# Mamba block with residual LayerNorm, then a gated feed-forward network

A Trainium2 kernel in raw Bass, and a series of changes to it. Each change is traced through the code, then its result is given.

The first stage walks 16 tiles of 512 tokens and runs 64 scan groups per tile on VectorE. ScalarE writes each group's decay into one of three PSUM banks, VectorE and GpSimd form the input products in `db`, and each step of four groups leaves its states in one of three slots of `h`. GpSimd multiplies those slots by `c_rows`, TensorE folds them into `p_y`, and most projections share the two banks of `p_mm` by slot tables. Ordering between engines is by semaphores, most with targets `t.count(per_tile, n)` that run on over the tiles, several of them started with a credit such as `SAVED0` or `HC0`. A second stage applies the gated feed-forward layers, in a split float32r branch or a float32 branch chosen by `flag`.

## The inputs

The reference program's inputs, by name, type and shape:

~~~text
L0_attn_hidden_states: float32 [4, 2048, 256]
L0_attn_in_proj_w: float32 [1024, 256]
L0_attn_conv_w: float32 [512, 4]
L0_attn_conv_b: float32 [512]
L0_attn_x_proj_w: float32 [96, 512]
L0_attn_dt_proj_w: float32 [512, 64]
L0_attn_dt_proj_b: float32 [512]
L0_attn_A_log: float32 [512, 16]
L0_attn_D_param: float32 [512]
L0_attn_out_proj_w: float32 [256, 512]
L0_ffn_w1_w: float32 [1024, 256]
L0_ffn_w1_s: float32 [1024]
L0_ffn_w2_w: float32 [1024, 256]
L0_ffn_w2_s: float32 [1024]
L0_ffn_h1_w: float32 [1024, 1024]
L0_ffn_h1_s: float32 [1024]
L0_ffn_h2_w: float32 [1024, 1024]
L0_ffn_h2_s: float32 [1024]
L0_ffn_w3_w: float32 [256, 1024]
L0_ffn_w3_s: float32 [256]
~~~

## The kernel

This version passes the check below. Parts that the changes do not touch are left out, as marked.

~~~python
import concourse.bass as bass
from concourse import mybir
from contextlib import ExitStack
import numpy as np
F32 = mybir.dt.float32
F32R = mybir.dt.float32r
BF16 = mybir.dt.bfloat16
I32 = mybir.dt.int32
ALU = mybir.AluOpType
ACT = mybir.ActivationFunctionType
P = 128
BATCH, SEQ, DM = 4, 2048, 256
DI, NS, DTR, TAPS = 512, 16, 64, 4
DH = 1024
NT = 512
TILES_B = SEQ // NT
TILES = BATCH * TILES_B
KM, KI, KH = DM // P, DI // P, DH // P
SUB = NT // P
GD, GN = 32, 4
QN = NS // GN
JC = P // GD
NK = KI * QN
NG = NK * JC
GC = QN * JC
HSTEPS, DBSTEPS, HCSTEPS = 3, 2, 2
QV = QN - 1
EPS = 1e-5
EXP_LN = "natural_log_exp_and_others"
RSQRT_SEED = float(0x5F3759DF)
class Tile:
    def __init__(self, b, tt):
        self.b, self.tt = b, tt
    def count(self, per_tile, n):
        return self.b * (self.OF_STEP * per_tile) + (self.tt * per_tile + n)
    def following(self):
        if self.tt + 1 < self.OF_STEP:
            return type(self)(self.b, self.tt + 1)
        return type(self)(self.b + 1, 0)
class SeqTile(Tile):
    OF_STEP = TILES_B
    def number(self):
        return self.b * TILES_B + self.tt if isinstance(self.b, int) else None
class PairTile(Tile):
    OF_STEP = 2
def exists(t):
    return t.number() is None or 0 <= t.number() < TILES
def is_first(t):
    return t.number() == 0
BEFORE = SeqTile(0, -1)
OPENING = SeqTile(0, 0)
SECOND = SeqTile(0, 1)
LAST_ROW = [SeqTile(BATCH - 1, tt) for tt in range(TILES_B)]
PAST = SeqTile(BATCH, 0)
OFF = 24
CONV_SLOTS = range(0, KI * TAPS)
SILU_U_SLOT = 17
XD_SLOTS = range(18, 18 + KI)
DT_SLOTS = (26, 42, 58, 10)
Z_SLOTS = range(29, 29 + KI * KM)
ROWS_SLOTS = (38, 40, 42, 46, 50)
ROWS = len(ROWS_SLOTS)
X_SLOTS = (43, 44, 45, 45, 47, 48, 49, 49)
ROWS_OF = (QN, QV, QN + 1, QN + 2, QN + 3)
ROWS_BANK, X_BANK = (1, 0, 1, 0, 1), (0, 1, 1, 0)
FOLD_AFTER = 10
SKIP_AFTER, GATE_AFTER = GC - JC + FOLD_AFTER + 1, GC - JC + FOLD_AFTER + 3
SILU_Z_SLOT = 53
OUT_SLOTS = {50: ((0, 0, 2),), 51: ((1, 0, 2),), 52: ((0, 3, 3), (1, 3, 3)), 54: ((2, 0, 3),), 55: ((3, 0, 3),)}
SUM_SLOTS = (53, 54, 56, 57)
EXP_LEAD = 2
DECAY_BANK = [g % 3 if g < NG - 1 else 1 for g in range(NG)]
H_SLOT = [k % HSTEPS if k < NK - 1 else 1 for k in range(NK)]
def holder_before(places, n):
    for back in range(1, len(places)):
        if places[(n - back) % len(places)] == places[n]:
            return n - back
def at_group(t, n):
    return (t, n) if n < NG else (t.following(), n - NG)
def dt_places(t, i, offset):
    for c in range(KI):
        if i == (DT_SLOTS[c] + offset) % NG:
            wraps = DT_SLOTS[c] + offset >= NG
            yield (t if c == KI - 1 or wraps else t.following()), c
def mamba_stage(nc, sems, xT, x, in_wT, conv_w, conv_b, xp_wT, dt_wT, dt_b, A_log, D_param, out_wT,
                fold, spread, ident, x1):
    ctx = ExitStack()
    with ctx:
        def sb(name, shape, dt=F32):
            return ctx.enter_context(nc.sbuf_tensor(name, shape, dt))
        def sem(name):
            return sems.enter_context(nc.semaphore(name))
        w_in = sb("w_in", [P, KM, 2 * DI])
        w_xp = sb("w_xp", [P, KI, DTR + 2 * NS])
        w_out = sb("w_out", [P, KI, DM])
        w_conv = sb("w_conv", [P, KI, TAPS, P])
        fold_w = sb("fold_w", [P, GD])
        w_dt = sb("w_dt", [DTR, DI])
        w_spread = sb("w_spread", [P, 2 * QN, P], F32R)
# ... lines 100 to 103 left out
        dpar = sb("dpar", [P, KI])
        a_neg = sb("a_neg", [P, NG])
        zeros = sb("zeros", [P, KI * (TAPS - 1)])
        xT_sb = sb("xT_sb", [P, KM, NT])
# ... lines 108 to 128 left out
        bank = [ctx.enter_context(nc.psum_tensor(f"bank{i}", [P, NT], F32)) for i in range(8)]
        p_mm, p_dt, p_b, p_y, decays = bank[0:2], bank[2], bank[3], bank[4], bank[5:8]
        weights_in = sem("weights_in")
        zeroed = sem("zeroed")
        a_exp = sem("a_exp")
        consts = sem("consts")
        xT_in, x_in, x1_out = sem("xT_in"), sem("x_in"), sem("x1_out")
        x_mm, z_mm, conv_mm, xd_mm, rows_mm, dt_mm, out_mm = (
            sem(s) for s in ("x_mm", "z_mm", "conv_mm", "xd_mm", "rows_mm", "dt_mm", "out_mm"))
        x_sb, z_sb, conv_sb, xd_sb, xd_lo, rows_sb, dt_sb, out_sb = (
            sem(s) for s in ("x_sb", "z_sb", "conv_sb", "xd_sb", "xd_lo", "rows_sb", "dt_sb", "out_sb"))
        halo, silu_u, silu_z = sem("halo"), sem("silu_u"), sem("silu_z")
        sp_act = sem("sp_act")
        sp_dve = sem("sp_dve")
        delta, du = sem("delta"), sem("du")
        d_in = [sem("d_in0"), sem("d_in1")]
        du_in = [sem("du_in0"), sem("du_in1")]
        b_bc = sem("b_bc")
        decay = sem("decay")
        db_dve, db_pool = sem("db_dve"), sem("db_pool")
        scanned = sem("scanned")
        saved = sem("saved")
        hc_done = sem("hc_done")
        folded = sem("folded")
        y_sb, gated = sem("y_sb"), sem("gated")
        ln_dve, ln_act, ln_pool, ln_out = sem("ln_dve"), sem("ln_act"), sem("ln_pool"), sem("ln_out")
        waited = sem("waited")
        N_NEWTON = 7
        DECAY0, SCANNED0, SAVED0, HC0, FOLDED0, DVE0, POOL0, OUT0 = 2 * GC, 2 * JC, NK, QN, HCSTEPS, 2 * QV, 2, SUB + 1
        COPIES = 16 * JC * GN
        block = ctx.enter_context(nc.Block())
        WEIGHTS = 12
        @block.sync
        def _(sp):
            for dst, src in (
                (w_in[:], in_wT.rearrange("(k p) e -> p k e", p=P)),
                (w_xp[:], xp_wT.rearrange("(k p) e -> p k e", p=P)),
                (w_dt[:], dt_wT),
                (w_out[:], out_wT.rearrange("(k p) e -> p k e", p=P)),
                (taps[:], conv_w.rearrange("(k p) w -> p k w", p=P)),
                (cb[:], conv_b),
                (dtb[:], dt_b),
                (dpar[:], D_param),
                (a_neg[:], A_log),
                (fold_w[:], fold),
                (db[:, 0, 0:2, :].rearrange("p a t -> p (a t)")[DTR:P], spread),
                (db[:, 1, 0, 0:P], ident),
            ):
                sp.dma_start(dst, src).then_inc(weights_in, 16)
            def load_xT(t):
                sp.dma_start(xT_sb[:], xT[t.b, :, t.tt * NT:(t.tt + 1) * NT]
                             .rearrange("(k p) t -> p k t", p=P)).then_inc(xT_in, 16)
            def copy_d(t, c):
                sp.wait_ge(delta, t.count(KI, c + 1))
                sp.sem_inc(waited, 1)
                sp.wait_ge(decay, t.count(NG, GC * (c - 1) + DECAY0))
                for j in range(JC):
                    for nn in range(GN):
                        sp.dma_start(d_bc[c % 2][nn * GD:(nn + 1) * GD, j, :],
                                     sp_r[c % 2][j * GD:(j + 1) * GD, :]).then_inc(d_in[c % 2], 16)
            def copy_du(t, c):
                sp.wait_ge(du, t.count(KI, c + 1))
                sp.sem_inc(waited, 1)
                sp.wait_ge(db_dve, t.count(KI * QV, QV * (c - 1) + DVE0))
                sp.sem_inc(waited, 1)
                sp.wait_ge(db_pool, t.count(KI, c - 1 + POOL0))
                for j in range(JC):
                    for nn in range(GN):
                        sp.dma_start(du_bc[c % 2][nn * GD:(nn + 1) * GD, j, :],
                                     sp_w[c % 2][j * GD:(j + 1) * GD, :]).then_inc(du_in[c % 2], 16)
            def copies(t, c):
                copy_d(t, c)
                copy_du(t, c)
            def load_next(t):
                sp.wait_ge(x_mm, t.count(KI, KI))
                sp.sem_inc(waited, 1)
                sp.wait_ge(z_mm, t.count(KI, KI))
                sp.sem_inc(waited, 1)
                load_xT(t.following())
            load_xT(OPENING)
            copies(OPENING, 0)
            load_next(OPENING)
            copies(OPENING, 1)
            copies(OPENING, 2)
            def tile(t):
                nxt = t.following()
                rows = slice(t.tt * NT, (t.tt + 1) * NT)
                sp.wait_ge(out_sb, t.count(SUB, OUT0))
                sp.sem_inc(waited, 1)
                sp.dma_start(x_nat[:], x[t.b, rows, :].rearrange("(s p) c -> p s c", p=P)).then_inc(x_in, 16)
                copies(t, 3)
                if exists(nxt):
                    copies(nxt, 0)
                if exists(nxt.following()):
                    load_next(nxt)
# ... lines 224 to 226 left out
                sp.wait_ge(ln_out, t.count(SUB, 2 * SUB))
                sp.sem_inc(waited, 1)
                sp.dma_start(x1[t.b, rows, :].rearrange("(s p) c -> p s c", p=P), res[:]).then_inc(x1_out, 16)
            with sp.Fori(0, BATCH - 1) as b:
                for tt in range(TILES_B):
# ... lines 232 to 236 left out
        def _(pe):
# ... lines 238 to 252 left out
            def z_product(t, j, k):
                if k == 0:
                    if j >= 2:
                        pe.wait_ge(z_sb, t.count(KI, j - 1))
                    elif j == 1:
                        pe.wait_ge(xd_sb, t.count(2, 2))
                        pe.wait_ge(xd_lo, t.count(1, 1))
                last = pe.matmul(p_mm[(1 + j) % 2][:], w_in[:, k, DI + j * P:DI + (j + 1) * P], xT_sb[:, k, :],
                                 start=k == 0, stop=k == KM - 1)
                if k == KM - 1:
                    last.then_inc(z_mm, 1)
# ... lines 264 to 292 left out
            def step_sizes(t, c):
                pe.wait_ge(xd_sb, t.count(2, 2))
                if not (is_first(t) and c == 0):
                    pe.wait_ge(sp_dve, t.count(2 * KI, 2 * c))
                pe.matmul(p_dt[:], w_dt[:, c * P:(c + 1) * P], xd[:], start=True, stop=True).then_inc(dt_mm, 1)
            def rows(t, r):
                nxt = t.following()
                if r < 2:
                    pe.wait_ge(xd_lo, t.count(1, 1))
                    pe.wait_ge(z_sb, t.count(KI, 3 + r))
                else:
                    pe.wait_ge(rows_sb, t.count(ROWS, 2 if r == 2 else r))
                    if r > 2 and exists(nxt):
                        pe.wait_ge(x_sb, nxt.count(KI, 1 if r == 3 else 3))
                spread_rows(p_mm[ROWS_BANK[r]], t, ROWS_OF[r], rows_mm)
            def spread_rows(dst, t, which, done):
                pe.matmul(dst[:], spread_w[:, which, :], bc[t.tt % 2][DTR:P, :], start=True, stop=True).then_inc(done, 1)
            def early(t, i):
                for use, slot in enumerate(X_SLOTS):
                    if i == slot:
                        x_product(t, *divmod(use, KM))
            def spread_b(t, k):
                c, q = divmod(k, QN)
                if k == 0:
                    pe.wait_ge(xd_lo, t.count(1, 1))
                pe.wait_ge(db_dve, t.count(KI * QV, QV * c + q + DVE0))
                spread_rows(p_b, t, q, b_bc)
            def fold_step(t, k):
                c, q = divmod(k, QN)
                if q == 0:
                    pe.wait_ge(y_sb, t.count(KI, c + 1))
                pe.wait_ge(hc_done, t.count(NK, k + 1 + HC0))
                for j in range(JC):
                    last = pe.matmul(p_y[GD * j:GD * j + GD, :], fold_w[:], hc[:, k % HCSTEPS, j, :],
                                     start=q == 0, stop=q == QN - 1, tile_position=(0, GD * j))
                last.then_inc(folded, 1)
# ... lines 329 to 377 left out
        def _(act):
# ... lines 379 to 384 left out
            def front(t, i):
# ... lines 386 to 407 left out
                elif i - 1 in ROWS_SLOTS:
# ... lines 409 to 413 left out
                    else:
                        q = ROWS_OF[r] - QN
                        act.wait_ge(hc_done, t.count(NK, q - QN + 1 + HC0))
                        dst = c_rows[:, q, :]
                    act.activation(dst, p_mm[ROWS_BANK[r]][:], ACT.Copy).then_inc(rows_sb, 1)
            def softplus(t, c, step):
                k, x_ps = c % 2, p_dt
                n = t.count(4 * KI, 4 * c)
                if step == 1:
                    act.wait_ge(dt_mm, t.count(KI, c + 1))
                    if not (is_first(t) and c == 0):
                        act.wait_ge(delta, t.count(KI, c))
                    act.activation(sp_e[:], x_ps[:], ACT.Abs, bias=dtb[:, c:c + 1]).then_inc(sp_act, 1)
                    act.wait_ge(sp_act, n + 1)
                    act.activation(sp_e[:], sp_e[:], ACT.Exp, scale=-1.0).then_inc(sp_act, 1)
                elif step == 2:
                    if not is_first(t) or c > 1:
                        act.wait_ge(d_in[k], t.count(2 * COPIES, COPIES * (c // 2)))
                        act.wait_ge(du, t.count(KI, c - 1))
                    act.activation(sp_r[k][:], x_ps[:], ACT.Relu, bias=dtb[:, c:c + 1]).then_inc(dt_sb, 1)
                    if not is_first(t) or c > 1:
                        act.wait_ge(du_in[k], t.count(2 * COPIES, COPIES * (c // 2)))
                    act.wait_ge(sp_act, n + 2)
                    act.activation(sp_w[k][:], sp_e[:], ACT.Identity, bias=1.0).then_inc(sp_act, 1)
                elif step == 3:
                    act.wait_ge(dt_sb, t.count(KI, c + 1))
                    act.activation(x_ps[:], sp_e[:], ACT.Ln, bias=1.0).then_inc(sp_act, 1)
            def early(t, i):
                if i == X_SLOTS[0]:
                    if t.tt == 0:
                        if not is_first(t):
                            act.wait_ge(conv_mm, SeqTile(t.b, -1).count(KI, KI))
                        act.activation(xb[:, :, 0:TAPS - 1],
                                       zeros[:].rearrange("p (k w) -> p k w", k=KI),
                                       ACT.Copy).then_inc(halo, 1)
                    else:
                        act.wait_ge(conv_mm, SeqTile(t.b, t.tt - 1).count(KI, KI))
                        act.wait_ge(x_sb, SeqTile(t.b, t.tt - 1).count(KI, KI))
                        act.activation(xb[:, :, 0:TAPS - 1], xb[:, :, NT:NT + TAPS - 1],
                                       ACT.Copy).then_inc(halo, 1)
                for j in range(KI):
                    if i == X_SLOTS[KM * j + KM - 1] + 1:
                        act.wait_ge(halo, t.count(1, 1))
                        act.wait_ge(x_mm, t.count(KI, j + 1))
                        act.activation(xb[:, j, TAPS - 1:], p_mm[X_BANK[j]][:], ACT.Copy).then_inc(x_sb, 1)
            def decay_of(t, g):
                c, j = g // GC, g % JC
                if g % GC == 0:
                    act.wait_ge(d_in[c % 2], t.count(2 * COPIES, COPIES * (c // 2 + 1)))
                act.wait_ge(scanned, t.count(NG, holder_before(DECAY_BANK, g) + 1 + SCANNED0))
                act.activation(decays[DECAY_BANK[g]][:], d_bc[c % 2][:, j, :], ACT.Exp,
                               scale=a_neg[:, g:g + 1]).then_inc(decay, 1)
            def save(t, k):
                act.wait_ge(scanned, t.count(NG, JC * (k + 1) + SCANNED0))
                src = (zeros[:, 0:JC] if t.tt == TILES_B - 1 else
                       h[:, H_SLOT[k], :, NT - 1:NT].rearrange("p a b -> p (a b)"))
                act.activation(state[:, JC * k:JC * (k + 1)], src, ACT.Copy).then_inc(saved, 1)
            def norm(t, i):
                if i == 7:
                    act.wait_ge(ln_dve, t.count(2 * SUB, 2 * SUB))
                    act.activation(var4[:], mv[:, :, 1:2].rearrange("p a b -> p (a b)"), ACT.Ln,
                                   bias=eps_col[:]).then_inc(ln_act, 1)
                    act.wait_ge(ln_act, t.count(2, 1))
                    act.activation(y4[:], var4[:], ACT.Exp, scale=-0.5).then_inc(ln_act, 1)
                elif i == 11:
                    act.wait_ge(ln_pool, t.count(N_NEWTON, N_NEWTON))
                    for s in range(SUB):
                        act.activation(res[:, s, :], res[:, s, :], ACT.Identity, scale=y4[:, s:s + 1],
                                       bias=nb4[:, s:s + 1]).then_inc(ln_out, 1)
            for i in range(X_SLOTS[0], X_SLOTS[-1] + 2):
                early(OPENING, i)
            def tile(t):
                nxt = t.following()
                for i in range(NG):
                    n = OFF + i
                    now, g = at_group(t, n + EXP_LEAD)
                    if exists(now):
# ... lines 491 to 512 left out
                norm(PAST, i)
        @block.gpsimd
        def _(pool):
            pool.memset(zeros[:], 0.0).then_inc(zeroed, 1)
            pool.sem_inc(hc_done, HC0)
            pool.sem_inc(db_pool, POOL0)
            def times_c(t, k):
                q = k % QN
                pool.wait_ge(scanned, t.count(NG, JC * (k + 1) + SCANNED0))
                if k < QN:
                    pool.wait_ge(rows_sb, t.count(ROWS, q + 2 if q else 1))
                pool.wait_ge(folded, t.count(NK, k - HCSTEPS + 1 + FOLDED0))
                pool.tensor_tensor(hc[:, k % HCSTEPS], h[:, H_SLOT[k]],
                                   c_rows[:, q, :].unsqueeze(1).broadcast_to([P, JC, NT]), ALU.mult).then_inc(hc_done, 1)
            def times_b(t, k):
                c = k // QN
                pool.wait_ge(du_in[c % 2], t.count(2 * COPIES, COPIES * (c // 2 + 1)))
                if c == 0:
                    pool.wait_ge(rows_sb, t.count(ROWS, 2))
                pool.wait_ge(scanned, t.count(NG, JC * (k - DBSTEPS + 1) + SCANNED0))
                pool.tensor_tensor(db[:, k % DBSTEPS], du_bc[c % 2][:],
                                   b_row[:].unsqueeze(1).broadcast_to([P, JC, NT]), ALU.mult).then_inc(db_pool, 1)
            def softplus(t, c, step):
                k = c % 2
                if step == 6:
                    pool.wait_ge(sp_dve, t.count(2 * KI, 2 * c + 2))
                    pool.wait_ge(dt_sb, t.count(KI, c + 1))
                    pool.tensor_tensor(sp_r[k][:], sp_r[k][:], sp_e[:], ALU.subtract).then_inc(delta, 1)
                elif step == 7:
                    pool.wait_ge(delta, t.count(KI, c + 1))
                    pool.wait_ge(silu_u, t.count(1, 1))
                    pool.tensor_tensor(sp_w[k][:], sp_r[k][:], uz[t.tt % 2][:, c, :], ALU.mult).then_inc(du, 1)
            def gate(t, c):
                pool.wait_ge(y_sb, t.count(KI, c + 1 + 1))
                pool.wait_ge(silu_z, t.count(1, 1))
                zs = uz[t.tt % 2]
                pool.tensor_tensor(zs[:, KI + c, :], zs[:, c, :], zs[:, KI + c, :], ALU.mult).then_inc(gated, 1)
            def norm(t):
                def done(n):
                    pool.wait_ge(ln_pool, t.count(N_NEWTON, n))
                    pool.sem_inc(waited, 1)
                var = mv[:, :, 1:2].rearrange("p a b -> p (a b)")
                mean = mv[:, :, 0:1].rearrange("p a b -> p (a b)")
                pool.wait_ge(ln_act, t.count(2, 2))
                pool.sem_inc(waited, 1)
                pool.tensor_scalar(var4[:], var, EPS, 1.0, ALU.add, ALU.mult).then_inc(ln_pool, 1)
                pool.tensor_tensor(a4[:], y4[:], y4[:], ALU.mult).then_inc(ln_pool, 1)
                done(2)
                pool.tensor_tensor(a4[:], a4[:], var4[:], ALU.mult).then_inc(ln_pool, 1)
                done(3)
                pool.tensor_scalar(a4[:], a4[:], -0.5, 1.5, ALU.mult, ALU.add).then_inc(ln_pool, 1)
                done(4)
                pool.tensor_tensor(y4[:], y4[:], a4[:], ALU.mult).then_inc(ln_pool, 1)
                done(5)
                pool.tensor_tensor(nb4[:], mean, y4[:], ALU.mult).then_inc(ln_pool, 1)
                done(6)
                pool.tensor_scalar(nb4[:], nb4[:], -1.0, 0.0, ALU.mult, ALU.add).then_inc(ln_pool, 1)
# ... lines 570 to 598 left out
        def _(dve):
# ... lines 600 to 609 left out
            dve.memset(res[:], 0.0).then_inc(out_sb, OUT0)
            dve.memset(state[:], 0.0).then_inc(saved, SAVED0)
            dve.sem_inc(scanned, SCANNED0)
            dve.sem_inc(db_dve, DVE0)
            dve.sem_inc(y_sb, 1)
            dve.sem_inc(x1_out, 16)
            def times_b(t, k):
                c, q = divmod(k, QN)
                dve.wait_ge(b_bc, t.count(KI * QV, QV * c + q + 1))
                if q == 0:
                    dve.wait_ge(du_in[c % 2], t.count(2 * COPIES, COPIES * (c // 2 + 1)))
                dve.wait_ge(scanned, t.count(NG, JC * (k - DBSTEPS + 1) + SCANNED0))
                dve.tensor_tensor(db[:, k % DBSTEPS], p_b[:].unsqueeze(1).broadcast_to([P, JC, NT]),
                                  du_bc[c % 2][:], ALU.mult).then_inc(db_dve, 1)
            def scan(t, g):
                k, j = divmod(g, JC)
                c, q = divmod(k, QN)
                dve.wait_ge(decay, t.count(NG, g + 1 + DECAY0))
                if j == 0:
                    if q < QV:
                        dve.wait_ge(db_dve, t.count(KI * QV, QV * c + q + 1 + DVE0))
                    else:
                        dve.wait_ge(db_pool, t.count(KI, c + 1 + POOL0))
                    before = holder_before(H_SLOT, k)
                    dve.wait_ge(saved, t.count(NK, before + 1 + SAVED0))
                    dve.wait_ge(hc_done, t.count(NK, before + 1 + HC0))
                dve.tensor_tensor_scan(h[:, H_SLOT[k], j, :], decays[DECAY_BANK[g]][:], db[:, k % DBSTEPS, j, :],
                                       state[:, g:g + 1], ALU.mult, ALU.add).then_inc(scanned, 1)
            def softplus(t, c, step):
                k = c % 2
                if step == 4:
                    dve.wait_ge(sp_act, t.count(4 * KI, 4 * c + 4))
                    dve.scalar_tensor_tensor(out=p_dt[:], in0=sp_w[k][:], scalar=-1.0, in1=p_dt[:],
                                             op0=ALU.add, op1=ALU.subtract).then_inc(sp_dve, 1)
                elif step == 5:
                    dve.wait_ge(sp_dve, t.count(2 * KI, 2 * c + 1))
                    dve.scalar_tensor_tensor(out=sp_e[:], in0=p_dt[:], scalar=0.0, in1=sp_e[:],
                                             op0=ALU.max, op1=ALU.subtract).then_inc(sp_dve, 1)
            def low_rows(t):
                rows = bc[t.tt % 2]
                dve.wait_ge(xd_sb, t.count(2, 2))
                dve.tensor_tensor(rows[DTR + 2 * NS:P, :], p_mm[0][DTR:DTR + 2 * NS, :],
                                  rows[DTR:DTR + 2 * NS, :].bitcast(F32), ALU.subtract).then_inc(xd_lo, 1)
            def skip(t, c):
                u = uz[t.tt % 2][:, c, :]
                dve.wait_ge(folded, t.count(NK, QN * (c + 1) + FOLDED0))
                dve.scalar_tensor_tensor(out=u, in0=u, scalar=dpar[:, c:c + 1], in1=p_y[:],
                                         op0=ALU.mult, op1=ALU.add).then_inc(y_sb, 1)
            def residual(t, s):
                dve.wait_ge(out_mm, t.count(SUB, s + 1))
                if s == 0:
                    dve.wait_ge(x_in, t.count(16, 16))
                dve.tensor_tensor(res[:, s, :], p_mm[s % 2][:, 0:DM], x_nat[:, s, :], ALU.add).then_inc(out_sb, 1)
            STATS_SLOT, AGGR_SLOT = 1, 5
            def norm(t, i):
                if STATS_SLOT <= i < STATS_SLOT + SUB:
                    s = i - STATS_SLOT
                    if s == 0:
                        dve.wait_ge(out_sb, t.count(SUB, OUT0))
                    dve.bn_stats(stats[:, s, :], res[:, s, :]).then_inc(ln_dve, 1)
                elif i == AGGR_SLOT:
                    dve.wait_ge(ln_dve, t.count(2 * SUB, SUB))
                    dve.sem_inc(waited, 1)
                    for s in range(SUB):
                        dve.bn_aggr(mv[:, s, :], stats[:, s, :]).then_inc(ln_dve, 1)
# ... lines 675 to 710 left out
N_RSTD = 3 + 4 * 4
# ... lines 712 to 725 left out
W_COLS = (2 * KM + 2 * KH) * DH + KH * DM
W1_AT, W2_AT, H1_AT, H2_AT, W3_AT = 0, KM * DH, 2 * KM * DH, (2 * KM + KH) * DH, (2 * KM + 2 * KH) * DH
def ffn_stage(nc, sems, ctx, split, branch, weights, x1, scales, s3, ident, out):
    tag = "s_" if split else "g_"
    WT = F32R if split else F32
    parts = 2 if split else 1
    def sb(name, shape, dt=F32):
        return ctx.enter_context(nc.sbuf_tensor(tag + name, shape, dt))
    def sem(name):
        return sems.enter_context(nc.semaphore(tag + name))
# ... lines 736 to 747 left out
    bank = [ctx.enter_context(nc.psum_tensor(f"{tag}bank{i}", [P, NT], F32)) for i in range(8)]
# ... lines 749 to 756 left out
    ln_dve, ln_out = sem("ln_dve"), sem("ln_out")
    waited = sem("waited")
    STEPS = TILES // PairTile.OF_STEP
    first = PairTile(0, 0)
    last_pair = [PairTile(STEPS - 1, tt) for tt in range(2)]
    def exists(t):
        return not isinstance(t.b, int) or t.b < STEPS
# ... lines 764 to 766 left out
    def _(sp):
        def body():
            for k in range(4):
                sp.dma_start(sc[:, k, :], scales[k]).then_inc(consts_in, 16)
            sp.dma_start(s3b[:], s3).then_inc(consts_in, 16)
            sp.dma_start(idn[:], ident).then_inc(consts_in, 16)
            def load(t):
                row = t.b * (2 * NT) + t.tt * NT
                sp.dma_start(x_nat[t.tt][:], x1[bass.ds(row, NT), :].rearrange("(s p) c -> p s c", p=P))\
                  .then_inc(x_in[t.tt], 16)
            def tile(t):
                if exists(t.following()):
                    sp.wait_ge(summed, t.count(SUB, SUB))
                    sp.sem_inc(waited, 1)
                    load(t.following())
                sp.wait_ge(ln_out, t.count(SUB, SUB))
                sp.sem_inc(waited, 1)
                sp.dma_start(out[bass.ds(t.b * (2 * NT) + t.tt * NT, NT), :]
                             .rearrange("(s p) c -> p s c", p=P), res[:]).then_inc(stored, 16)
# ... lines 786 to 794 left out
    def _(pe):
        def body():
            pe.wait_ge(consts_in, 16 * 6)
            def product(dst, n_k, w_at, ins, rows_w, cols, wait=None):
                for k in range(n_k):
                    if wait:
                        wait(k)
                    for j in range(parts):
                        last = pe.matmul(dst, weights[:, w_at + k * rows_w + cols:w_at + k * rows_w + cols + P],
                                         ins[j][:, k, :], start=k == 0 and j == 0,
                                         stop=k == n_k - 1 and j == parts - 1)
                return last
            def transposes(t):
                pe.wait_ge(x_in[t.tt], t.b * 16 + 16)
                for k in range(KM):
                    if t is not first:
                        pe.wait_ge(scaled, PairTile(t.b, t.tt - 1).count(SUB, SUB))
                    for s in range(SUB):
                        last = pe.transpose(p_o[k][:, s * P:(s + 1) * P], x_nat[t.tt][:, s, k * P:(k + 1) * P],
                                            idn[:])
                    last.then_inc(tr_mm, 1)
            def gated(t):
                pe.wait_ge(xt_lo if split else xt_hi, t.count(KM, KM))
                for m in range(KH):
                    pe.wait_ge(silu, t.count(KH, m + 1))
                    product(p_w1[m % 2][:], KM, W1_AT, x_t[t.tt], DH, m * P).then_inc(w1_mm, 1)
                    pe.wait_ge(gate, t.count(KH, m + 1))
                    product(p_w2[m % 2][:], KM, W2_AT, x_t[t.tt], DH, m * P).then_inc(w2_mm, 1)
            def hidden(t, layer):
                w_at = (H1_AT, H2_AT)[layer]
                done = lo if split else (gate, gelu)[layer]
                def arrived(k):
                    if split:
                        pe.wait_ge(lo, t.count(L3, layer * KH + k + 1))
                    elif layer == 0:
                        pe.wait_ge(gate, t.count(KH, k + 1 + 2))
                    else:
                        pe.wait_ge(gelu, t.count(2 * KH, k + 1 + 2))
                for m in range(KH):
                    pe.wait_ge(gelu, t.count(2 * KH, layer * KH + m + 1))
                    product(p_h[m % 2][:], KH, w_at, acts[layer], DH, m * P,
                            arrived if m == 0 else None).then_inc(h_mm, 1)
                    if layer == 1 and m == 3 and exists(t.following()):
                        transposes(t.following())
            def output(t):
                for s in range(SUB):
                    if s < 2:
                        nxt = t.following() if exists(t.following()) else t
                        pe.wait_ge(xt_lo if split else xt_hi, nxt.count(KM, s + 1))
                    else:
                        pe.wait_ge(scaled, t.count(SUB, s - 1 + 4))
# ... lines 846 to 856 left out
            def tile(t):
                hidden(t, 0)
                hidden(t, 1)
                output(t)
                if exists(t.following()):
                    gated(t.following())
# ... lines 863 to 871 left out
    def _(act):
        def body():
# ... lines 874 to 876 left out
            def transposed(t):
                for k in range(KM):
                    act.wait_ge(tr_mm, t.count(KM, k + 1))
                    act.activation(x_t[t.tt][0][:, k, :], p_o[k][:], ACT.Copy).then_inc(xt_hi, 1)
            def high(t, c):
                if c < KH:
                    act.wait_ge(gate, t.count(KH, c + 1 + 2))
                else:
                    act.wait_ge(gelu, t.count(2 * KH, c - KH + 1 + 2))
                act.activation(acts[(c // KH) % 2][0][:, c % KH, :], hring[c % 3][:], ACT.Copy).then_inc(hi, 1)
# ... lines 887 to 912 left out
            def tile(t):
                hidden(t, 0)
                hidden(t, 1)
                if exists(t.following()):
                    gated(t.following())
# ... lines 918 to 926 left out
    def _(dve):
        def body():
# ... lines 929 to 933 left out
            def transposed(t):
                if split:
                    for k in range(KM):
                        dve.wait_ge(xt_hi, t.count(KM, k + 1))
                        dve.tensor_tensor(x_t[t.tt][1][:, k, :], p_o[k][:], x_t[t.tt][0][:, k, :].bitcast(F32),
                                          ALU.subtract).then_inc(xt_lo, 1)
            def low(t, c):
                a = acts[(c // KH) % 2]
                dve.wait_ge(hi, t.count(L3, c + 1))
                dve.tensor_tensor(a[1][:, c % KH, :], hring[c % 3][:], a[0][:, c % KH, :].bitcast(F32),
                                  ALU.subtract).then_inc(lo, 1)
# ... lines 945 to 957 left out
            def hidden(t, layer):
                for m in range(KH):
                    if split:
                        low(t, (layer + 1) * KH + m)
                    if layer == 1 and m == 4 and exists(t.following()):
                        transposed(t.following())
            def residual(t):
                for s in range(SUB):
                    dve.wait_ge(o_mm, t.count(SUB, s + 1))
                    if s == 0:
                        dve.wait_ge(stored, t.count(16, 16))
                    dve.tensor_tensor(res[:, s, :], p_o[s % 2][:, 0:DM], s3b[:], ALU.mult).then_inc(scaled, 1)
                    dve.wait_ge(scaled, t.count(SUB, s + 1 + 4))
                    dve.tensor_tensor(res[:, s, :], res[:, s, :], x_nat[t.tt][:, s, :], ALU.add).then_inc(summed, 1)
            N_LN = 2 * SUB + 1 + 3 + 16
            def norm(t):
                count = [2 * SUB]
                def link(ins):
                    count[0] += 1
                    ins.then_inc(ln_dve, 1)
                    dve.wait_ge(ln_dve, t.count(N_LN, count[0]))
                dve.wait_ge(summed, t.count(SUB, SUB + 4))
                for s in range(SUB):
                    dve.bn_stats(stats[:, s, :], res[:, s, :]).then_inc(ln_dve, 1)
                dve.wait_ge(ln_dve, t.count(N_LN, SUB))
                dve.sem_inc(waited, 1)
                for s in range(SUB):
                    dve.bn_aggr(mv[:, s, :], stats[:, s, :]).then_inc(ln_dve, 1)
                dve.wait_ge(ln_dve, t.count(N_LN, 2 * SUB))
                link(dve.tensor_copy(var4[:], mv[:, :, 1:2].rearrange("p a b -> p (a b)")))
                for n in range(N_RSTD):
                    link(rstd_step(dve, n, var4, y4, a4))
                for s in range(SUB):
                    dve.tensor_scalar(res[:, s, :], res[:, s, :], mv[:, s, 0:1], y4[:, s:s + 1],
                                      ALU.subtract, ALU.mult).then_inc(ln_out, 1)
            def tile(t):
                hidden(t, 0)
                hidden(t, 1)
                residual(t)
                if exists(t.following()):
                    gated(t.following())
                norm(t)
# ... lines 1000 to 1007 left out
def weight_pieces(a):
    for name in ("w1T", "w2T", "h1T", "h2T", "w3T"):
        w = a[name]
        for k in range(w.shape[0] // P):
            yield w[k * P:(k + 1) * P, :]
def round_weights(nc, sems, ctx, a, flag):
# ... lines 1014 to 1017 left out
    weights = ctx.enter_context(nc.sbuf_tensor("weights_r", [P, W_COLS], F32R))
    with ExitStack() as own:
        stage = [own.enter_context(nc.sbuf_tensor(f"stage{i}", [P, DH], F32)) for i in range(ring)]
        lost = [own.enter_context(nc.sbuf_tensor(f"lost{i}", [P, DH], BF16)) for i in range(2)]
        ones = own.enter_context(nc.sbuf_tensor("ones", [P, P], BF16))
        losses = own.enter_context(nc.sbuf_tensor("losses", [P, 1], F32))
        total = own.enter_context(nc.psum_tensor("total", [P, NT], F32))
        loaded = [sems.enter_context(nc.semaphore(f"w_loaded{i}")) for i in range(ring)]
        ones_set, rounded, took, counted, summed, checked = (
            sems.enter_context(nc.semaphore(s)) for s in
            ("ones_set", "w_rounded", "w_took", "w_counted", "w_summed", "w_checked"))
        with nc.Block() as block:
            @block.sync
            def _(sp):
                for i, piece in enumerate(pieces):
                    if i >= ring:
                        sp.wait_ge(took, i - ring + 1)
                    sp.dma_start(stage[i % ring][:, 0:cols[i]], piece).then_inc(loaded[i % ring], 16)
            @block.scalar
            def _(act):
                for i in range(n):
                    act.wait_ge(loaded[i % ring], 16 * (i // ring + 1))
                    act.activation(weights[:, at[i]:at[i] + cols[i]], stage[i % ring][:, 0:cols[i]],
                                   ACT.Copy).then_inc(rounded, 1)
# ... lines 1042 to 1058 left out
            def _(pe):
                pe.wait_ge(ones_set, 1)
                for i in range(n):
# ... lines 1062 to 1069 left out
                    last.then_inc(counted, 1)
    return weights
def load_float32_weights(nc, sems, ctx, a, branch):
    weights = ctx.enter_context(nc.sbuf_tensor("weights_f32", [P, W_COLS], F32))
    loaded = sems.enter_context(nc.semaphore("weights_f32_in"))
    with nc.Block() as block:
        @block.sync
        def _(sp):
            def body():
                at = n = 0
                for piece in weight_pieces(a):
                    sp.dma_start(weights[:, at:at + piece.shape[1]], piece).then_inc(loaded, 16)
                    at += piece.shape[1]
                    n += 1
                sp.wait_ge(loaded, 16 * n)
            branch(sp, body)
    return weights
def program(nc, a, x1, out):
    with ExitStack() as sems:
        mamba_stage(nc, sems, a["xT"], a["x"], a["in_wT"], a["conv_w"], a["conv_b"], a["xp_wT"], a["dt_wT"],
                    a["dt_b"], a["A_log"], a["D_param"], a["out_wT"], a["fold"], a["spread"], a["ident"], x1)
        x1_rows, out_rows = (v.rearrange("b l c -> (b l) c") for v in (x1, out))
        scales = [a["s1"], a["s2"], a["sh1"], a["sh2"]]
        flag = sems.enter_context(nc.sbuf_tensor("flag", [P, 1], I32))
        def when(value):
            def branch(eng, body):
                exact = eng.value_load(flag[0:1, 0:1], min_val=0, max_val=1)
                with eng.If(exact == value):
                    body()
            return branch
        with ExitStack() as ctx:
            weights = round_weights(nc, sems, ctx, a, flag)
            ffn_stage(nc, sems, ctx, True, when(1), weights, x1_rows, scales, a["s3"], a["ident"], out_rows)
        with ExitStack() as ctx:
            weights = load_float32_weights(nc, sems, ctx, a, when(0))
            ffn_stage(nc, sems, ctx, False, when(0), weights, x1_rows, scales, a["s3"], a["ident"], out_rows)
def shape_constants():
    fold = np.zeros((P, GD), np.float32)
    spread = np.zeros((2, 2 * NS, 2 * QN, P), np.float32)
    for p in range(P):
        nn, dd = divmod(p, GD)
        fold[p, dd] = 1
        for r in range(2 * QN):
            spread[:, GN * r + nn, r, p] = 1
    return fold, spread.reshape(4 * NS, -1), np.eye(P, dtype=np.float32)
def kernel(**inputs):
# ... lines 1116 to 1119 left out
    def column(x):
        return np.ascontiguousarray(x.reshape(-1, P).T)
    a_log = v["attn_A_log"].reshape(KI, JC, GD, QN, GN).transpose(4, 2, 0, 3, 1).reshape(P, NG)
    arrays = {
        "x": v["attn_hidden_states"],
        "xT": v["attn_hidden_states"].transpose(0, 2, 1),
        "in_wT": v["attn_in_proj_w"].T, "conv_w": v["attn_conv_w"], "conv_b": column(v["attn_conv_b"]),
        "xp_wT": v["attn_x_proj_w"].T, "dt_wT": v["attn_dt_proj_w"].T, "dt_b": column(v["attn_dt_proj_b"]),
        "A_log": a_log, "D_param": column(v["attn_D_param"]), "out_wT": v["attn_out_proj_w"].T,
        "fold": fold, "spread": spread, "ident": ident,
        "w1T": v["ffn_w1_w"].T, "w2T": v["ffn_w2_w"].T, "h1T": v["ffn_h1_w"].T, "h2T": v["ffn_h2_w"].T,
        "w3T": v["ffn_w3_w"].T,
        "s1": column(v["ffn_w1_s"]), "s2": column(v["ffn_w2_s"]), "sh1": column(v["ffn_h1_s"]),
        "sh2": column(v["ffn_h2_s"]), "s3": np.broadcast_to(v["ffn_w3_s"], (P, DM)),
    }
    arrays = {k: np.ascontiguousarray(x) for k, x in arrays.items()}
    nc = bacc.Bacc("TRN2", target_bir_lowering=False, num_devices=1)
    aps = {k: nc.dram_tensor(f"in_{k}", x.shape, mybir.dt.from_np(x.dtype), kind="ExternalInput").ap()
           for k, x in arrays.items()}
    x1 = nc.dram_tensor("x1", (BATCH, SEQ, DM), F32, kind="Internal").ap()
    out = nc.dram_tensor("out", (BATCH, SEQ, DM), F32, kind="ExternalOutput").ap()
    program(nc, aps, x1, out)
    r = run_bass_kernel_spmd(nc, [{f"in_{k}": x for k, x in arrays.items()}], core_ids=[0])
    return r.results[0]["out"]
~~~

## The check

Each version is built for the chip and then run in the instruction-level simulator with its race detector on. The run must end, and the outputs must be finite and agree with the reference within bounds. A version can fail by a data race (a PSUM bank conflict among them), a semaphore race, a deadlock, NaN or inf, wrong values, a read of memory that it has not written, or a refusal by the build. The simulator fills memory that was never written with NaN and refuses most reads of bytes that still belong to an earlier tile.

## Change 1, to the kernel above

~~~diff
--- before.py
+++ after.py
@@ -70,11 +70,10 @@
 SUM_SLOTS = (53, 54, 56, 57)
 EXP_LEAD = 2
 DECAY_BANK = [g % 3 if g < NG - 1 else 1 for g in range(NG)]
-H_SLOT = [k % HSTEPS if k < NK - 1 else 1 for k in range(NK)]
-def holder_before(places, n):
-    for back in range(1, len(places)):
-        if places[(n - back) % len(places)] == places[n]:
-            return n - back
+def decay_bank_before(g):
+    for back in range(1, NG):
+        if DECAY_BANK[(g - back) % NG] == DECAY_BANK[g]:
+            return g - back
 def at_group(t, n):
     return (t, n) if n < NG else (t.following(), n - NG)
 def dt_places(t, i, offset):
@@ -460,13 +459,13 @@
                 c, j = g // GC, g % JC
                 if g % GC == 0:
                     act.wait_ge(d_in[c % 2], t.count(2 * COPIES, COPIES * (c // 2 + 1)))
-                act.wait_ge(scanned, t.count(NG, holder_before(DECAY_BANK, g) + 1 + SCANNED0))
+                act.wait_ge(scanned, t.count(NG, decay_bank_before(g) + 1 + SCANNED0))
                 act.activation(decays[DECAY_BANK[g]][:], d_bc[c % 2][:, j, :], ACT.Exp,
                                scale=a_neg[:, g:g + 1]).then_inc(decay, 1)
             def save(t, k):
                 act.wait_ge(scanned, t.count(NG, JC * (k + 1) + SCANNED0))
                 src = (zeros[:, 0:JC] if t.tt == TILES_B - 1 else
-                       h[:, H_SLOT[k], :, NT - 1:NT].rearrange("p a b -> p (a b)"))
+                       h[:, k % HSTEPS, :, NT - 1:NT].rearrange("p a b -> p (a b)"))
                 act.activation(state[:, JC * k:JC * (k + 1)], src, ACT.Copy).then_inc(saved, 1)
             def norm(t, i):
                 if i == 7:
@@ -522,7 +521,7 @@
                 if k < QN:
                     pool.wait_ge(rows_sb, t.count(ROWS, q + 2 if q else 1))
                 pool.wait_ge(folded, t.count(NK, k - HCSTEPS + 1 + FOLDED0))
-                pool.tensor_tensor(hc[:, k % HCSTEPS], h[:, H_SLOT[k]],
+                pool.tensor_tensor(hc[:, k % HCSTEPS], h[:, k % HSTEPS],
                                    c_rows[:, q, :].unsqueeze(1).broadcast_to([P, JC, NT]), ALU.mult).then_inc(hc_done, 1)
             def times_b(t, k):
                 c = k // QN
@@ -630,10 +629,9 @@
                         dve.wait_ge(db_dve, t.count(KI * QV, QV * c + q + 1 + DVE0))
                     else:
                         dve.wait_ge(db_pool, t.count(KI, c + 1 + POOL0))
-                    before = holder_before(H_SLOT, k)
-                    dve.wait_ge(saved, t.count(NK, before + 1 + SAVED0))
-                    dve.wait_ge(hc_done, t.count(NK, before + 1 + HC0))
-                dve.tensor_tensor_scan(h[:, H_SLOT[k], j, :], decays[DECAY_BANK[g]][:], db[:, k % DBSTEPS, j, :],
+                    dve.wait_ge(saved, t.count(NK, k - HSTEPS + 1 + SAVED0))
+                    dve.wait_ge(hc_done, t.count(NK, k - HSTEPS + 1 + HC0))
+                dve.tensor_tensor_scan(h[:, k % HSTEPS, j, :], decays[DECAY_BANK[g]][:], db[:, k % DBSTEPS, j, :],
                                        state[:, g:g + 1], ALU.mult, ALU.add).then_inc(scanned, 1)
             def softplus(t, c, step):
                 k = c % 2
~~~

The change drops `H_SLOT`, so `scan`, `save` and `times_c` index `h` by `k % HSTEPS`, with `scan` waiting on step `k - HSTEPS`, and `decay_bank_before` serves `DECAY_BANK` alone. Two things are to be checked: whether `decay_bank_before` names the last earlier group in each bank of `decays`, and whether `saved` and `hc_done` cover the slot's last holder when `scan` starts a new tile.

`decay_bank_before` walks back from `g` through `DECAY_BANK` modulo NG = 64 and returns the first match. The table holds g % 3 up to 62 and 1 at 63. Group 0 gets -4 (group 60), group 1 gets -1 (group 63), group 2 gets -2 and group 63 gets 61. Each is the last user of its bank, so `decay_of` is right.

Step 15 now writes slot 15 % 3 = 0, and step 0 of the next tile writes slot 0 again. At k = 0 `scan` waits for `saved` at `t.count(16, 14)` and `hc_done` at `t.count(16, 2)`. After the credits of 16 and 4, both mean fourteen of the previous tile's sixteen steps. Step 13 is the last covered, and it held slot 1.

`times_c` for step 15 reads slot 0 once `scanned` reaches group 63, and the next `scan` can already be writing columns 0 to 511 there. `save` for step 15 is equally uncovered, but takes four values; the GpSimd read of 2048 columns is the wider window. The accesses to `h` race.

Verdict: it fails with a data race.

Result: the version failed with a data race.

~~~text
RaceCondition: Single-core race (core 0)
READ(h) without proper synchronization with prior op WRITE(h) which is DVE instruction #122, but this READ is only synchronized with DVE instructions through #121.
Prior Instruction I-8671 : DVE TensorScalarPtr wait:S[hc_done]>=R[DVE_tmp_8668] out=[dt.float32@h_set:[[6144, 128], [1, 512]]] in=[dt.float32@bank5_set:[[512, 128], [1, 512]], dt.float32@state_set:[[64, 128], [1, 1]], dt.float32@db_set:[[4096, 128], [1, 512]]] op0=AluOpType.mult reverse0=False op1=AluOpType.add reverse1=False apply_transpose=False is_tensor_scalar_addr=False is_scalar_tensor_tensor=True is_tensor_tensor_scan=True negate_second_output=False  update:S[scanned]++1
[cut]
~~~

## Change 2, to the kernel above

~~~diff
--- before.py
+++ after.py
@@ -56,18 +56,18 @@
 CONV_SLOTS = range(0, KI * TAPS)
 SILU_U_SLOT = 17
 XD_SLOTS = range(18, 18 + KI)
-DT_SLOTS = (26, 42, 58, 10)
-Z_SLOTS = range(29, 29 + KI * KM)
-ROWS_SLOTS = (38, 40, 42, 46, 50)
+DT_SLOTS = (24, 38, 54, 6)
+Z_SLOTS = range(26, 26 + KI * KM)
+ROWS_SLOTS = (42, 44, 46, 50, 54)
 ROWS = len(ROWS_SLOTS)
-X_SLOTS = (43, 44, 45, 45, 47, 48, 49, 49)
+X_SLOTS = (47, 48, 49, 49, 51, 52, 53, 53)
 ROWS_OF = (QN, QV, QN + 1, QN + 2, QN + 3)
 ROWS_BANK, X_BANK = (1, 0, 1, 0, 1), (0, 1, 1, 0)
 FOLD_AFTER = 10
 SKIP_AFTER, GATE_AFTER = GC - JC + FOLD_AFTER + 1, GC - JC + FOLD_AFTER + 3
-SILU_Z_SLOT = 53
-OUT_SLOTS = {50: ((0, 0, 2),), 51: ((1, 0, 2),), 52: ((0, 3, 3), (1, 3, 3)), 54: ((2, 0, 3),), 55: ((3, 0, 3),)}
-SUM_SLOTS = (53, 54, 56, 57)
+SILU_Z_SLOT = 40
+OUT_SLOTS = {55: ((0, 0, 2),), 56: ((1, 0, 2),), 57: ((0, 3, 3), (1, 3, 3)), 59: ((2, 0, 3),), 60: ((3, 0, 3),)}
+SUM_SLOTS = (58, 59, 61, 62)
 EXP_LEAD = 2
 DECAY_BANK = [g % 3 if g < NG - 1 else 1 for g in range(NG)]
 H_SLOT = [k % HSTEPS if k < NK - 1 else 1 for k in range(NK)]
@@ -83,7 +83,7 @@
             wraps = DT_SLOTS[c] + offset >= NG
             yield (t if c == KI - 1 or wraps else t.following()), c
 def mamba_stage(nc, sems, xT, x, in_wT, conv_w, conv_b, xp_wT, dt_wT, dt_b, A_log, D_param, out_wT,
-                fold, spread, ident, x1):
+                fold, spread, ident, d_rows, du_rows, x1):
     ctx = ExitStack()
     with ctx:
         def sb(name, shape, dt=F32):
@@ -143,6 +143,7 @@
         delta, du = sem("delta"), sem("du")
         d_in = [sem("d_in0"), sem("d_in1")]
         du_in = [sem("du_in0"), sem("du_in1")]
+        d_out, du_out = ([sem(f"{s}_out{i}") for i in range(2)] for s in ("d", "du"))
         b_bc = sem("b_bc")
         decay = sem("decay")
         db_dve, db_pool = sem("db_dve"), sem("db_pool")
@@ -155,7 +156,7 @@
         waited = sem("waited")
         N_NEWTON = 7
         DECAY0, SCANNED0, SAVED0, HC0, FOLDED0, DVE0, POOL0, OUT0 = 2 * GC, 2 * JC, NK, QN, HCSTEPS, 2 * QV, 2, SUB + 1
-        COPIES = 16 * JC * GN
+        COPIES = 16 * GN
         block = ctx.enter_context(nc.Block())
         WEIGHTS = 12
         @block.sync
@@ -178,27 +179,26 @@
             def load_xT(t):
                 sp.dma_start(xT_sb[:], xT[t.b, :, t.tt * NT:(t.tt + 1) * NT]
                              .rearrange("(k p) t -> p k t", p=P)).then_inc(xT_in, 16)
-            def copy_d(t, c):
+            def copies(t, c):
+                k = c % 2
                 sp.wait_ge(delta, t.count(KI, c + 1))
+                sp.dma_start(d_rows[k], sp_r[k][:]).then_inc(d_out[k], 16)
+                sp.wait_ge(du, t.count(KI, c + 1))
+                sp.dma_start(du_rows[k], sp_w[k][:]).then_inc(du_out[k], 16)
+                sp.wait_ge(decay, t.count(NG, GC * (c - 1) + DECAY0))
                 sp.sem_inc(waited, 1)
-                sp.wait_ge(decay, t.count(NG, GC * (c - 1) + DECAY0))
-                for j in range(JC):
-                    for nn in range(GN):
-                        sp.dma_start(d_bc[c % 2][nn * GD:(nn + 1) * GD, j, :],
-                                     sp_r[c % 2][j * GD:(j + 1) * GD, :]).then_inc(d_in[c % 2], 16)
-            def copy_du(t, c):
-                sp.wait_ge(du, t.count(KI, c + 1))
-                sp.sem_inc(waited, 1)
+                sp.wait_ge(d_out[k], t.count(32, 16 * (c // 2 + 1)))
+                for nn in range(GN):
+                    sp.dma_start(d_bc[k][nn * GD:(nn + 1) * GD, :, :],
+                                 d_rows[k].rearrange("(j d) t -> d j t", d=GD)).then_inc(d_in[k], 16)
                 sp.wait_ge(db_dve, t.count(KI * QV, QV * (c - 1) + DVE0))
                 sp.sem_inc(waited, 1)
                 sp.wait_ge(db_pool, t.count(KI, c - 1 + POOL0))
-                for j in range(JC):
-                    for nn in range(GN):
-                        sp.dma_start(du_bc[c % 2][nn * GD:(nn + 1) * GD, j, :],
-                                     sp_w[c % 2][j * GD:(j + 1) * GD, :]).then_inc(du_in[c % 2], 16)
-            def copies(t, c):
-                copy_d(t, c)
-                copy_du(t, c)
+                sp.sem_inc(waited, 1)
+                sp.wait_ge(du_out[k], t.count(32, 16 * (c // 2 + 1)))
+                for nn in range(GN):
+                    sp.dma_start(du_bc[k][nn * GD:(nn + 1) * GD, :, :],
+                                 du_rows[k].rearrange("(j d) t -> d j t", d=GD)).then_inc(du_in[k], 16)
             def load_next(t):
                 sp.wait_ge(x_mm, t.count(KI, KI))
                 sp.sem_inc(waited, 1)
@@ -1084,10 +1084,10 @@
                 sp.wait_ge(loaded, 16 * n)
             branch(sp, body)
     return weights
-def program(nc, a, x1, out):
+def program(nc, a, rows, x1, out):
     with ExitStack() as sems:
         mamba_stage(nc, sems, a["xT"], a["x"], a["in_wT"], a["conv_w"], a["conv_b"], a["xp_wT"], a["dt_wT"],
-                    a["dt_b"], a["A_log"], a["D_param"], a["out_wT"], a["fold"], a["spread"], a["ident"], x1)
+                    a["dt_b"], a["A_log"], a["D_param"], a["out_wT"], a["fold"], a["spread"], a["ident"], *rows, x1)
         x1_rows, out_rows = (v.rearrange("b l c -> (b l) c") for v in (x1, out))
         scales = [a["s1"], a["s2"], a["sh1"], a["sh2"]]
         flag = sems.enter_context(nc.sbuf_tensor("flag", [P, 1], I32))
@@ -1138,6 +1138,7 @@
            for k, x in arrays.items()}
     x1 = nc.dram_tensor("x1", (BATCH, SEQ, DM), F32, kind="Internal").ap()
     out = nc.dram_tensor("out", (BATCH, SEQ, DM), F32, kind="ExternalOutput").ap()
-    program(nc, aps, x1, out)
+    rows = [[nc.dram_tensor(f"{s}_rows{i}", (P, NT), F32, kind="Internal").ap() for i in range(2)] for s in ("d", "du")]
+    program(nc, aps, rows, x1, out)
     r = run_bass_kernel_spmd(nc, [{f"in_{k}": x for k, x in arrays.items()}], core_ids=[0])
     return r.results[0]["out"]
~~~

The change routes the `sp_r` and `sp_w` broadcasts through DRAM buffers `d_rows` and `du_rows`, with fewer, larger copies and a smaller `COPIES`, and moves the slot tables. Two things are to be checked: whether each `d_rows[k]` and `du_rows[k]` is rewritten only after the copies reading it have landed, and whether the new slots leave the waits on `p_mm` banks free of a cycle.

The `Relu` into `sp_r[k]` stands behind `act.wait_ge(d_in[k], t.count(2 * COPIES, COPIES * (c // 2)))`. Each use of `k` posts 4 copies of 16 on `d_in[k]`: 64 = `COPIES`, 128 per tile. The wait is the whole total of earlier reads of `d_rows[k]`. `dt_sb` then `delta` follow that `Relu`, and SP rewrites `d_rows[k]` after `delta`. For `du_rows[k]`, the `Identity` into `sp_w[k]` waits for all of `du_in[k]`; step 4 waits for all four `sp_act` counts, its own among them, and steps 5 to 7 lead to `du`. Both buffers are safe.

`ROWS_SLOTS` and `X_SLOTS` all move by 4, z ends at 33 and output starts at 55. Bank 1 takes z2, r0, r2, x1, x2, r4 and bank 0 takes z3, r1, x0, r3, x3, so each count names the same predecessor. Product r2 at 46 needs the evacuation at 45, r3 at 50 those at 47 and 49, r4 at 54 those at 51 and 53. The `hc_done` waits for `c_rows` name the previous tile's steps 12 to 15, whose `times_c` skips `rows_sb` since k >= QN. Each of these waits points backwards.

Verdict: it passes the check.

Result: the version passed the check.

## Change 3, to the kernel above

~~~diff
--- before.py
+++ after.py
@@ -466,7 +466,7 @@
             def save(t, k):
                 act.wait_ge(scanned, t.count(NG, JC * (k + 1) + SCANNED0))
                 src = (zeros[:, 0:JC] if t.tt == TILES_B - 1 else
-                       h[:, H_SLOT[k], :, NT - 1:NT].rearrange("p a b -> p (a b)"))
+                       h[:, k % HSTEPS, :, NT - 1:NT].rearrange("p a b -> p (a b)"))
                 act.activation(state[:, JC * k:JC * (k + 1)], src, ACT.Copy).then_inc(saved, 1)
             def norm(t, i):
                 if i == 7:
~~~

The change makes `save` read the final column of `h` from slot `k % HSTEPS` instead of `H_SLOT[k]`. Two things are to be checked: whether the slot `save` reads is the one `scan` wrote for every `k` up to `NK - 1`, and whether the `saved` wait in `scan` protects that slot from being overwritten during the read.

`H_SLOT[k]` is k % 3 for k up to 14 and 1 at k = 15, while 15 % 3 = 0. `scan` still writes step 15 into slot 1, so `save` at k = 15 takes its four columns from slot 0, which step 12 filled. For `t.tt` below 3, `state[:, 60:64]` receives another step's values; the other fifteen steps agree.

Slot 0 is next written by step 0 of the following tile. There `holder_before(H_SLOT, 0)` returns -4, so `scan` waits for `saved` at `t.count(16, 13)`. After the credit of 16 that is thirteen saves of the previous tile, steps 0 to 12. The save of step 15 is the sixteenth. Its own wait, `scanned` at `t.count(64, 72)` with a credit of 8, ends with group 63 of its own tile.

Once group 63 is done, VectorE can therefore write `h[:, 0, j, :]`, for `j` from 1 to 3, for the new tile while ScalarE reads column 511 of each `j` in the same slot. This race on `h` is met at the read; the wrong state matters only when outputs are compared.

Verdict: it fails with a data race.

Result: the version failed with a data race.

~~~text
RaceCondition: Single-core race (core 0)
READ(h) without proper synchronization with prior op WRITE(h) which is DVE instruction #124, but this READ is only synchronized with DVE instructions through #122.
Prior Instruction I-8678 : DVE TensorScalarPtr wait:S[decay]>=R[DVE_tmp_8675] out=[dt.float32@h_set+512:[[6144, 128], [1, 512]]] in=[dt.float32@bank6_set:[[512, 128], [1, 512]], dt.float32@state_set+1:[[64, 128], [1, 1]], dt.float32@db_set+512:[[4096, 128], [1, 512]]] op0=AluOpType.mult reverse0=False op1=AluOpType.add reverse1=False apply_transpose=False is_tensor_scalar_addr=False is_scalar_tensor_tensor=True is_tensor_tensor_scan=True negate_second_output=False  update:S[scanned]++1
[cut]
~~~
